# A change to a kernel

A Trainium2 kernel in raw Bass. Each change is traced through the code before it is run; then its result is given, and at the end why.

## The inputs

From the reference program:

~~~python
kernel_name = 'mk_early_fusion_d2_tok_img1024_r4_232fd7'
~~~

The reference program's inputs, by name, type and shape:

~~~text
x: float32 [16, 3, 96, 96]
txt: float32 [16, 128, 256]
L0_tok_cls_token: float32 [1, 1, 256]
L0_tok_cls_pos_embedding: float32 [1, 1, 256]
L0_tok_ln1_g: float32 [768]
L0_tok_ln1_b: float32 [768]
L0_tok_W: float32 [768, 256]
L0_tok_bias: float32 [256]
L0_tok_ln2_g: float32 [256]
L0_tok_ln2_b: float32 [256]
L0_attn_wq: float32 [256, 256]
L0_attn_wk_a: float32 [64, 256]
L0_attn_wk_b: float32 [256, 64]
L0_attn_wv_a: float32 [64, 256]
L0_attn_wv_b: float32 [256, 64]
L0_attn_wo: float32 [256, 256]
L0_ffn_w_red: float32 [256, 16]
L0_ffn_wg: float32 [8, 16]
L0_ffn_w1: float32 [8, 256, 1024]
L0_ffn_b1: float32 [8, 1024]
L0_ffn_w2: float32 [8, 1024, 256]
L0_ffn_b2: float32 [8, 256]
L1_attn_Wqk: float32 [256, 128]
L1_attn_bqk: float32 [128]
L1_attn_gamma: float32 [2, 128]
L1_attn_beta: float32 [2, 128]
L1_attn_Wv: float32 [256, 256]
L1_attn_bv: float32 [256]
L1_attn_rel_emb: float32 [32, 1]
L1_ffn_router_w: float32 [256, 8]
L1_ffn_router_b: float32 [8]
L1_ffn_w1: float32 [8, 256, 1024]
L1_ffn_b1: float32 [8, 1024]
L1_ffn_w2: float32 [8, 1024, 256]
L1_ffn_b2: float32 [8, 256]
~~~

## The kernel

This version passes the check below. Parts that the changes do not touch are left out, as marked.

~~~python
import math
from contextlib import ExitStack
import numpy as np
import concourse.bass as bass
from concourse import mybir
ALU = mybir.AluOpType
ACT = mybir.ActivationFunctionType
AX = mybir.AxisListType
F32 = mybir.dt.float32
F16 = mybir.dt.float16
F32R = mybir.dt.float32r
BF16 = mybir.dt.bfloat16
I32 = mybir.dt.int32
EPS = 1e-5
B, D = 16, 256
PATCH, HP, NTXT = 768, 6, 128
NPATCH = HP * HP
SEQ = 1 + NPATCH + NTXT
TOK = B * SEQ
TP, NT = 120, 22
PT, NPT = 2 * NPATCH, B // 2
KP = PATCH // 128
GROUPS = (range(0, 5), range(5, 11), range(11, 16), range(16, 22))
DK = D // 128
NH, HD = 16, 16
LAT = 64
MAIN, REM = 128, SEQ - 128
PAIR = 2 * SEQ
REM_B = 64
NU = NH // 2
OW = HD + 1
E, F, GD = 8, 1024, 16
FK = F // 128
RB = 6
SLOT = 128
# ... lines 36 to 41 stand in the diff
    with ExitStack() as ctx:
        def sb(name, shape, dt=F32):
            return ctx.enter_context(nc.sbuf_tensor(name, shape, dt))
        NX = 3
# ... lines 46 to 53 left out
        cls = sb("cls_rows", [B, 2, D])
# ... lines 55 to 73 left out
        ps = m.ps
# ... lines 75 to 82 left out
        with nc.Block() as block:
            @block.sync
            def _(sp):
# ... lines 86 to 93 left out
                for n, name in enumerate(("cls", "cls_pos")):
                    sp.dma_start(cls[:, n, :], d[name].to_broadcast([B, D])).then_inc(small_in, 16)
# ... lines 96 to 113 left out
                sp.dma_start(m.xs.rearrange("(p r) d -> p r d", p=128),
                             m.zero_row[:].unsqueeze(1).to_broadcast([128, SLOTS // 128, D])).then_inc(m.zero_out, 16)
                for dst, src in m.expert_loads:
                    sp.dma_start(dst, src).then_inc(m.expert_in, 16)
# ... lines 118 to 142 left out
            def _(pool):
# ... lines 144 to 155 left out
                pool.tensor_tensor(m.wq[:], m.wq[:], cos_q, ALU.mult).then_inc(rot_parts, 1)
                pool.tensor_tensor(m.wq_swap[:], m.wq_swap[:], sin_q, ALU.mult).then_inc(rot_parts, 1)
                pool.tensor_tensor(kb, kb, m.rot_cos[0:LAT, 1, :], ALU.mult).then_inc(rot_parts, 1)
                pool.tensor_tensor(kb_swap, kb_swap, m.rot_sin[0:LAT, 1, :], ALU.mult).then_inc(rot_parts, 1)
# ... lines 160 to 171 left out
            def _(dve):
# ... lines 173 to 187 left out
                def norm_patches(j):
                    if j >= NX:
                        dve.wait_ge(xp_ready, j - NX + 1)
                    dve.tensor_scalar(xn[:, j % NX, :], x[:, j, :], mv[:, j, 0:1], rstd[:, j:j + 1],
                                      ALU.subtract, ALU.mult).then_inc(xn_ready, 1)
# ... lines 193 to 201 left out
                def norm_tokens(n):
                    invert(n, std2_done, std2, rstd2, rstd2_done)
                    for j in HALVES[n]:
                        dve.scalar_tensor_tensor(tok[:, j, :], tok[:, j, :], mv2[:, j, 0:1], rows[:, 1, :],
                                                 ALU.subtract, ALU.mult).then_inc(scaled, 1)
                    if n == 0:
                        dve.wait_ge(peb_done, 1)
                    for j in HALVES[n]:
                        dve.wait_ge(scaled, j + 1)
                        dve.scalar_tensor_tensor(tok[:, j, :], tok[:, j, :], rstd2[:, j:j + 1], pe_b[:],
                                                 ALU.mult, ALU.add).then_inc(placed, 1)
# ... lines 213 to 221 left out
                for j in range(NPT):
# ... lines 223 to 227 left out
                    dve.tensor_tensor(xg[:, j % 2], ps[:, j % NX, 0:KP * PT].rearrange("p (k t) -> p k t", k=KP), gain,
                                      ALU.mult).then_inc(xg_ready, 1)
# ... lines 230 to 238 left out
def normalise(nc, sem, m, tag, source=None, source_pe=None, use_pe=None, on_sync=None, on_pool=None):
    with ExitStack() as ctx:
        def sb(name, shape, dt=F32):
            return ctx.enter_context(nc.sbuf_tensor(name + tag, shape, dt))
# ... lines 243 to 249 left out
        ps = m.ps
        XB, BANKS = 2, 4
        last_group = len(GROUPS) - 1
        with nc.Block() as block:
# ... lines 254 to 262 left out
            def _(dve):
# ... lines 264 to 277 left out
                def scale(g):
# ... lines 279 to 282 left out
                    for t in GROUPS[g]:
                        dve.tensor_scalar(m.xn[:, t, :], m.h[:, t, :], mv[:, t, 0:1], rstd[:, t:t + 1],
                                          ALU.subtract, ALU.mult).then_inc(xn_ready, 1)
# ... lines 286 to 321 left out
            def _(act):
# ... lines 323 to 326 left out
                def keep(g):
                    for t in GROUPS[g]:
                        act.wait_ge(xp_ready, t + 1)
                        act.copy(m.xT[:, :, t * TP:(t + 1) * TP],
# ... lines 331 to 334 left out
                    deviation(g + 1)
                    keep(g)
                keep(last_group)
def attend0(nc, sem, m):
# ... lines 339 to 360 stand in the diff
        LOOPS = (B - 2) // 2
        def turns(eng, step):
            step(0, 0, True, False)
            with eng.Fori(0, LOOPS) as i:
                step(i * 2 + 1, 1, False, False)
                step(i * 2 + 2, 0, False, False)
            step(B - 1, 1, False, True)
        with nc.Block() as block:
            @block.tensor
            def _(pe):
                def project_latents(t):
                    pe.wait_ge(oT_done, t)
                    for c in range(DK):
                        last = pe.matmul(ps[:, KB, 0:SEQ], m.wlat[:, c, :], m.xT[:, c, bass.ds(t * SEQ, SEQ)],
                                         start=(c == 0), stop=(c == DK - 1))
                    last.then_inc(lat_ps, 1)
                def project_q(t):
                    for n in range(DK):
                        for c in range(DK):
                            last = pe.matmul(ps[:, QB, n * SEQ:(n + 1) * SEQ], m.wq[:, c, n * 128:(n + 1) * 128],
                                             m.xT[:, c, bass.ds(t * SEQ, SEQ)], start=(c == 0), stop=(c == DK - 1))
                    last.then_inc(q_ps, 1)
                def project_k(t):
                    pe.wait_ge(lat_sb, t + 1)
                    for n in range(DK):
                        last = pe.matmul(ps[:, KB, n * SEQ:(n + 1) * SEQ], m.wkb[0:LAT, n * 128:(n + 1) * 128],
                                         lat[0:LAT, :], start=True, stop=True)
                    last.then_inc(k_ps, 1)
                def project_v(t):
                    pe.wait_ge(q_sb, t + 1)
                    pe.wait_ge(lat_sb, t + 1)
                    pe.matmul(ps[:, QB, 0:D], lat[LAT:128, 0:MAIN], m.wvb[LAT:128, :], start=True, stop=True)
                    pe.matmul(ps[0:3 * REM, QB, D:2 * D], lat3[LAT:128].rearrange("p t r -> p (t r)"),
                              m.wvb[LAT:128, :], start=True, stop=True).then_inc(v_ps, 1)
                def scores(t, n, u):
                    if u == 0:
                        pe.wait_ge(kd_ready, t + 1)
# ... lines 398 to 407 stand in the diff
                        pe.transpose(ps[:, T + n, s * 128:(s + 1) * 128], p[:, n, 0:MAIN, s], m.ident[:])
                    pe.transpose(ps[0:3 * REM, T + n, 384:512], p[:, n, MAIN:SEQ, :].rearrange("p t s -> p (t s)"),
                                 m.ident[:]).then_inc(pT_ready, 1)
                def weigh_values(t, n, u):
                    bank, at = O + u // 4, (u % 4) * 4 * OW
                    if u == 0:
                        pe.wait_ge(v_sb, t + 1)
                    if u % 4 == 0:
                        pe.wait_ge(o_norm, t * 2 + u // 4 + 1)
                    pe.wait_ge(pT_sb, t * NU + u + 1)
                    out = ps[:, bank, at:at + 4 * OW]
                    for s in range(3):
                        pe.matmul(out, pT[:, u % 2, s * 128:(s + 1) * 128], v[:, n, u, s, :],
                                  start=(u % 4 == 0 and s == 0), stop=False, skip_group_check=True)
                    last = pe.matmul(out, pT[0:3 * REM, u % 2, 384:512], vr[:, n, u].rearrange("p a w -> p (a w)"),
# ... lines 423 to 425 left out
                def turn_out(t):
                    pe.wait_ge(o_norm, t * 2 + 4)
                    for s in range(2):
                        for ab in range(2):
                            last = pe.transpose(ps[:, KB, (2 * s + ab) * 128:(2 * s + ab + 1) * 128],
                                                o[:, s, ab].rearrange("p u w -> p (u w)"), m.ident[:])
                    last.then_inc(oT_ready, 1)
# ... lines 433 to 447 stand in the diff
                            if u == 1:
                                pe.wait_ge(v_sb, t + 1)
                                project_q(t + 1)
                            if u == 2:
                                project_k(t + 1)
                            if u == 3:
                                project_v(t + 1)
                project_latents(0)
                project_q(0)
# ... lines 457 to 464 stand in the diff
            def _(dve):
                dve.memset(v[:], 0.0).then_inc(v_blank, 1)
                dve.memset(ps[:, S:S + 4, :], 0.0)
                dve.wait_ge(v_blank, 1)
                for n in range(2):
                    for s, blk in ((0, 0), (1, 1), (2, 2), (2, 3)):
                        c = blk * OW + HD
                        dve.memset(v[:, n, :, s, c:c + 1], 1.0)
                    dve.tensor_copy(vr[:, n, :, :, HD], m.rem_mask[0:3 * REM, :].unsqueeze(1)
# ... lines 474 to 480 stand in the diff
                    rps = ps[0:3 * REM, QB, D:2 * D].rearrange("p (u a w) -> p u a w", u=NU, a=2)
                    vb = v[:, n].rearrange("p u s (a w) -> p u s a w", a=4)
                    for ab in range(2):
                        dve.tensor_copy(vb[:, :, ab, ab, 0:HD], vps[:, :, ab])
                    dve.tensor_copy(vb[:, :, 2, 2:4, 0:HD], vps)
                    for s in range(2):
                        last = dve.tensor_tensor(
                            vr[:, n, :, 2 * s:2 * s + 2, 0:HD], rps,
                            m.rem_mask[0:3 * REM, 2 * s:2 * s + 2].unsqueeze(1).unsqueeze(3)
                            .to_broadcast([3 * REM, NU, 2, HD]), ALU.mult)
                    last.then_inc(v_sb, 1)
                def normalise_out(t, half):
# ... lines 493 to 496 left out
                    dve.tensor_tensor(o[:].rearrange("p s a u w -> p u (s a) w")[:, 4 * half:4 * half + 4],
                                      out[:, :, :, 0:HD],
                                      rs[:, half].unsqueeze(3).to_broadcast([128, 4, 4, HD]), ALU.mult)\
                       .then_inc(o_norm, 1)
                def keep_probs(g, n):
                    dve.wait_ge(pT_ready, g + 1)
                    dve.tensor_copy(pT[:, n], ps[:, T + n, :]).then_inc(pT_sb, 1)
                def step(t, n, first, last):
                    for u in range(NU):
                        dve.wait_ge(s_ready, t * NU + u + 1)
                        dve.tensor_reduce(nmax[:, u % 2, :], ps[:, S + u % 2, 0:3 * SEQ]
                                          .rearrange("p (s t) -> p s t", s=3), AX.X, ALU.max, negate=True)\
                           .then_inc(max_ready, 1)
                        if not (first and u == 0):
                            keep_probs(t * NU + u - 1, (u - 1) % 2)
                        if u == 1 and not first:
                            normalise_out(t - 1, 1)
                        if u == 5:
# ... lines 515 to 524 stand in the diff
                keep_probs(B * NU - 1, 1)
                normalise_out(B - 1, 1)
            @block.gpsimd
            def _(pool):
                pool.memset(qd[:], 0.0).then_inc(qd_blank, 1)
                pool.wait_ge(qd_blank, 1)
# ... lines 531 to 546 stand in the diff
                        split_heads(i * 2 + n, n)
            @block.scalar
            def _(act):
                act.sem_inc(exps_done, 2)
                act.sem_inc(o_norm, 2)
                act.sem_inc(oT_done, 2)
                def keep_latents(t):
                    act.wait_ge(lat_ps, t + 1)
                    act.copy(lat[:], ps[:, KB, 0:SEQ])
                    act.copy(lat3[LAT:128], ps[LAT:128, KB, MAIN:SEQ].unsqueeze(2).to_broadcast([LAT, REM, 3]))\
# ... lines 557 to 563 stand in the diff
                             ps[:, KB, 0:256].rearrange("p (a t) -> p a t", a=2))
                    for ab in range(2):
                        c0 = 256 + ab * (128 + REM_B)
                        last = act.copy(m.xT[:, ab, bass.ds(t * SEQ + MAIN, REM)], ps[:, KB, c0:c0 + REM])
                    last.then_inc(oT_done, 1)
                def step(t, n, first, last):
                    for u in range(NU):
                        act.wait_ge(max_ready, t * NU + u + 1)
                        for s in range(3):
                            x = act.activation(p[:, u % 2, :, s], ps[:, S + u % 2, s * SEQ:(s + 1) * SEQ], ACT.Exp,
                                               bias=nmax[:, u % 2, s:s + 1])
                        x.then_inc(exps_done, 1)
                        if u == 0 and not last:
# ... lines 577 to 583 stand in the diff
                turns(act, step)
                out_back(B - 1)
def project0_and_norm(nc, sem, m, d):
    y_ready = sem("wo_ready")
    ps = m.ps
# ... lines 589 to 594 stand in the diff
        if t >= 2:
            pe.wait_ge(h_ready, t - 1)
        for c in range(DK):
            last = pe.matmul(ps[0:TP, t % 2, 0:D], m.xT[:, c, t * TP:(t + 1) * TP], m.wo[:, c, :],
# ... lines 599 to 610 left out
def combine0_and_norm(nc, sem, m):
    gathered = [sem(f"c0_gathered_{g}") for g in range(len(GROUPS))]
    def on_pool(pool):
        for g, tiles in enumerate(GROUPS):
# ... lines 615 to 617 left out
    def source(dve, t, h_ready):
# ... lines 619 to 621 left out
        dve.scalar_tensor_tensor(m.h[:, t, :], m.back[:, t, :], m.gate[:, t:t + 1], m.h[:, t, :],
                                 ALU.mult, ALU.add).then_inc(h_ready, 1)
# ... lines 624 to 639 left out
    ps = m.ps
    normalise(nc, sem, m, "_3", use_pe=use_pe, on_sync=on_sync)
def build(nc, d, out):
    with ExitStack() as ctx:
        def sb(name, shape, dt=F32, into=ctx):
            return into.enter_context(nc.sbuf_tensor(name, shape, dt))
# ... lines 646 to 655 left out
        m.ps = ctx.enter_context(nc.psum_tensor("psum", [128, 8, 512], F32))
# ... lines 657 to 667 left out
        m.zero_out, m.attn_in, m.expert_in = kept("zero_out"), kept("attn_in"), kept("expert_in")
        m.h_in = [kept(f"h_in_{g}") for g in range(len(GROUPS))]
        m.ring_in = [kept("expert1_in_0"), kept("expert1_in_1")]
        m.w_red_in, m.router_in, m.rows_out = kept("w_red_in"), kept("router_in"), kept("rows_out")
# ... lines 672 to 677 stand in the diff
                m.wlat = sb("wlat", [128, DK, 128], into=attn)
                m.wkb = sb("wkb", [128, D], into=attn)
                m.wvb = sb("wvb", [128, D], into=attn)
                m.rem_mask = sb("rem_mask", [128, 4], into=attn)
                m.head_mask = sb("head_mask", [128, 8], into=attn)
                m.zero_row = sb("zero_row", [128, D], into=attn)
                with ExitStack() as first:
                    m.wq_swap = sb("wq_swap", [128, DK, D], into=first)
                    m.wkb_swap = sb("wkb_swap", [128, D], into=first)
                    m.rot_cos = sb("rot_cos", [128, 2, D], into=first)
                    m.rot_sin = sb("rot_sin", [128, 2, D], into=first)
                    m.attn_loads = [
# ... lines 690 to 694 left out
                        (m.rot_cos[:], d["rot_cos"].unsqueeze(0).to_broadcast([128, 2, D])),
                        (m.rot_sin[:], d["rot_sin"].unsqueeze(0).to_broadcast([128, 2, D]))]
# ... lines 697 to 727 left out
def route0(nc, sem, m, d):
    with ExitStack() as ctx:
# ... lines 730 to 744 left out
        before = tmp("before", [TP, TP])
        ones = tmp("ones_tp", [TP, TP])
# ... lines 747 to 750 left out
        first = tmp("first_max", [TP, NT])
# ... lines 752 to 768 left out
        ps = m.ps
        with nc.Block() as block:
# ... lines 771 to 780 left out
            def _(pe):
# ... lines 782 to 800 left out
                pe.matmul(ps[0:TP, 3, 0:NT * E], ones[:], oh_f, start=True, stop=True).then_inc(cnt_ps, 1)
                pe.matmul(ps[0:TP, 4, 0:NT * E], before[:], oh_f, start=True, stop=True).then_inc(rank_ps, 1)
            @block.scalar
            def _(act):
                act.wait_ge(wgsum, 1)
                act.activation(wgs[:, 1:2], wgs[:, 0:1], ACT.Sqrt).then_inc(wgrt, 1)
                act.copy(red[:], ps[0:TP, RB, 0:NT * GD]).then_inc(red_sb, 1)
                act.wait_ge(red_ps, 1)
                act.copy(redT[:], ps[:, 1, 0:3 * TP].rearrange("p (g t) -> p g t", g=3)).then_inc(red_sb, 1)
# ... lines 810 to 812 left out
            def _(dve):
                dve.memset(ones[:], 1.0)
                dve.wait_ge(tabs_in, 16 * 8)
                dve.tensor_tensor(wg2[:], wg[:], wg[:], ALU.mult).then_inc(wgsq, 1)
# ... lines 817 to 823 left out
                dve.tensor_scalar(wg2[:], wg[:], wgs[:, 3:4], None, ALU.mult).then_inc(wgn, 1)
# ... lines 825 to 827 left out
                dve.tensor_tensor(wgd[:], ps[:, 7, 64:64 + E].unsqueeze(1).to_broadcast([128, 8, E]), diag[:],
                                  ALU.mult).then_inc(wgd_sb, 1)
# ... lines 830 to 835 left out
                dve.tensor_tensor(z[:], lps, over(mx[:]), ALU.subtract).then_inc(step, 1)
# ... lines 837 to 839 left out
                dve.tensor_tensor(eq[:], eq[:], i8, ALU.mult).then_inc(step, 1)
                dve.wait_ge(step, 4)
                dve.tensor_reduce(first[:], eq[:], AX.X, ALU.min).then_inc(step, 1)
                dve.wait_ge(step, 5)
                dve.tensor_tensor(oh[:], over(first[:]), i8, ALU.is_equal).then_inc(step, 1)
# ... lines 845 to 851 left out
                dve.tensor_tensor_scan(incl[:].rearrange("p e t -> p (e t)"), keep[:].rearrange("p e t -> p (e t)"),
                                       cs[:].rearrange("p e t -> p (e t)"), 0.0, ALU.mult, ALU.add).then_inc(step, 1)
                dve.wait_ge(step, 10)
                dve.tensor_tensor(big[:], incl[:, :, NT - 1].unsqueeze(2).to_broadcast([TP, E, 21]),
                                  rows128[:].unsqueeze(1).to_broadcast([TP, E, 21]), ALU.is_gt).then_inc(step, 1)
                dve.tensor_tensor(cs[:], incl[:], cs[:], ALU.subtract).then_inc(step, 1)
# ... lines 858 to 860 left out
                dve.tensor_tensor_scan(cumt[:], ones[:, 0:E], ntile[:], 0.0, ALU.mult, ALU.add).then_inc(step, 1)
                dve.wait_ge(step, 14)
                dve.tensor_tensor(base[:], cumt[:], ntile[:], ALU.subtract).then_inc(step, 1)
                dve.wait_ge(step, 15)
                dve.tensor_scalar(base[:], base[:], float(SLOT), None, ALU.mult).then_inc(step, 1)
# ... lines 866 to 872 left out
                dve.tensor_tensor(rank[:], rank[:], oh[:], ALU.mult).then_inc(step, 1)
# ... lines 874 to 877 left out
                dve.tensor_tensor(past[:], tiles_j[:].unsqueeze(2).to_broadcast([1, SLOT_TILES, E]),
                                  cumt[0:1, :].unsqueeze(1).to_broadcast([1, SLOT_TILES, E]), ALU.is_ge).then_inc(step, 1)
# ... lines 880 to 891 left out
def experts0(nc, sem, m, d):
    with ExitStack() as ctx:
# ... lines 894 to 906 left out
        ps = m.ps
# ... lines 908 to 914 left out
        with nc.Block() as block:
            @block.sync
            def _(sp):
                sp.dma_start(b1T[:], d["b1T"]).then_inc(b_in, 16)
                sp.dma_start(b2[:], d["b2"].unsqueeze(0).to_broadcast([128, E, D])).then_inc(b_in, 16)
# ... lines 920 to 926 left out
            def _(pe):
# ... lines 928 to 966 left out
                pe.wait_ge(m.expert_in, 32 * E)
# ... lines 968 to 1033 left out
def attend1(nc, sem, m, d):
    with ExitStack() as ctx:
        def sb(name, shape, dt=F32):
            return ctx.enter_context(nc.sbuf_tensor(name, shape, dt))
        PAIRS = B // 2
        W = PAIR + REM
# ... lines 1040 to 1047 left out
        mask = sb("a1_mask", [128, W])
# ... lines 1049 to 1064 left out
        ps = m.ps
        QB, VB = 0, 2
# ... lines 1067 to 1072 left out
        with nc.Block() as block:
            @block.sync
            def _(sp):
# ... lines 1076 to 1087 left out
                for b in range(2):
                    sp.dma_start(bias[:, b * SEQ:(b + 1) * SEQ], strip(128, SEQ)).then_inc(bias_in, 16)
                    sp.dma_start(bias[64 * b:64 * b + REM, PAIR:W], strip(REM, REM)).then_inc(bias_in, 16)
# ... lines 1091 to 1094 left out
            def _(pe):
# ... lines 1096 to 1098 left out
                for p in range(PAIRS):
# ... lines 1100 to 1117 left out
                    last.then_inc(v_ps, 1)
# ... lines 1119 to 1152 left out
                pe.wait_ge(q_sb, PAIRS)
                pe.wait_ge(k_sb, PAIRS)
                pe.wait_ge(v_sb, PAIRS)
# ... lines 1156 to 1168 left out
            def _(pool):
# ... lines 1170 to 1174 left out
                for p in range(PAIRS):
                    if p >= 2:
                        pool.wait_ge(v_ps, p - 1)
                    pair = m.xT[:, :, p * PAIR:(p + 1) * PAIR].rearrange("p c (b t) -> p c b t", b=2)
                    pool.tensor_copy(xr[:, p % 2, :, :, 0:REM], pair[:, :, :, MAIN:SEQ]).then_inc(x_rem, 1)
                def find_zeros(p):
# ... lines 1181 to 1183 left out
                    pool.tensor_scalar(z[:, p % 2], y[:, p % 2], 0.0, 1e-6, ALU.is_equal, ALU.mult).then_inc(y_zero, 1)
                def apply_mask(p):
                    pool.wait_ge(recip, p + 1)
                    pool.tensor_tensor(r[:, p % 2], r[:, p % 2], mask[:], ALU.mult).then_inc(masked, 1)
# ... lines 1188 to 1193 left out
            def _(dve):
                dve.memset(ps[:, SB, :], 0.0)
                dve.wait_ge(rel_ps, 1)
                dve.tensor_scalar(relv[:], ps[:, REL, :], float(128 ** 0.5), None, ALU.mult).then_inc(rel_sb, 1)
                dve.wait_ge(w_in, 16 * 7)
                for p in range(PAIRS):
                    n, cols = p % 2, slice(p * PAIR, (p + 1) * PAIR)
                    dve.wait_ge(qk_sb, p + 1)
                    dve.tensor_scalar(q[:, cols], qk[:, n], cst[:, 1:2], cst[:, 3:4], ALU.mult, ALU.add).then_inc(q_sb, 1)
                    dve.tensor_scalar(k[:, cols], qk[:, n], cst[:, 2:3], cst[:, 4:5], ALU.mult, ALU.add).then_inc(k_sb, 1)
                    dve.wait_ge(v_ps, p + 1)
                    bank = VB + 2 * n
                    dve.tensor_tensor(v[:, p], ps[:, bank:bank + 2, :].rearrange("p k (b n) -> p (k b) n", b=2)[:, 0:3],
                                      bv[:].unsqueeze(1).to_broadcast([128, 3, D]), ALU.add).then_inc(v_sum, 1)
                dve.wait_ge(bias_in, 64)
                dve.tensor_scalar(bias[:], bias[:], 1.0 / STD, -MU / STD, ALU.mult, ALU.add).then_inc(bias_sc, 1)
                dve.wait_ge(bias_sc, 1)
                def argument(p):
# ... lines 1212 to 1215 left out
                    dve.scalar_tensor_tensor(y[:, p % 2], ps[:, SB + p % 2, 0:W], 1.0 / (SEQ * STD), bias[:],
                                             ALU.mult, ALU.add).then_inc(y_raw, 1)
# ... lines 1218 to 1222 left out
                def attention(p):
# ... lines 1224 to 1227 left out
                    dve.tensor_tensor(at[:, p % 2], gl[:, p % 2], r[:, p % 2], ALU.mult).then_inc(attn, 1)
# ... lines 1229 to 1245 left out
            def _(act):
                act.wait_ge(w_in, 16 * 7)
                for p in range(PAIRS):
                    act.wait_ge(qk_ps, p + 1)
                    if p >= 2:
                        act.wait_ge(q_sb, p - 1)
                        act.wait_ge(k_sb, p - 1)
                    act.activation(qk[:, p % 2], ps[:, QB + p % 2, 0:PAIR], ACT.Silu, bias=cst[:, 0:1]).then_inc(qk_sb, 1)
                    act.wait_ge(v_sum, p + 1)
                    act.activation(v[:, p], v[:, p], ACT.Silu).then_inc(v_sb, 1)
# ... lines 1256 to 1272 left out
def scores1(nc, sem, m):
    with ExitStack() as ctx:
# ... lines 1275 to 1280 left out
        ps = m.ps
        with nc.Block() as block:
# ... lines 1283 to 1287 left out
            def _(dve):
                def over(a):
                    return a.unsqueeze(2).to_broadcast([TP, NT, E])
                dve.tensor_tensor(z[:], ps[0:TP, RB, 0:NT * E].rearrange("p (t e) -> p t e", e=E),
                                  m.rb[:].unsqueeze(1).to_broadcast([TP, NT, E]), ALU.add).then_inc(step, 1)
# ... lines 1293 to 1295 left out
                dve.tensor_tensor(z[:], z[:], over(mx[:]), ALU.subtract).then_inc(step, 1)
# ... lines 1297 to 1302 left out
def choose1(nc, sem, m, d):
    with ExitStack() as ctx:
# ... lines 1305 to 1308 left out
        bits = tmp("bits", [TP, NB, 3], I32)
# ... lines 1310 to 1314 left out
        ones = tmp("ones_c1", [TP, TP])
        before = tmp("before_c1", [TP, TP])
# ... lines 1317 to 1329 left out
        part = tmp("row_in_tile", [TP, NT, E], F16)
# ... lines 1331 to 1341 left out
        ps = m.ps
# ... lines 1343 to 1349 left out
        with nc.Block() as block:
# ... lines 1351 to 1358 left out
            def _(dve):
                dve.memset(thr[:], 0).then_inc(init, 1)
                dve.memset(ones[:], 1.0).then_inc(init, 1)
# ... lines 1362 to 1365 left out
                with dve.Fori(0, NB // UNROLL) as i:
                    for n in range(UNROLL):
# ... lines 1368 to 1379 left out
                        dve.scalar_tensor_tensor(thr[:, n, 1:4, :], ps[0:TP, 0, 0:3 * E].rearrange("p (c e) -> p c e", e=E),
                                                 float(TOPK), cand[:].bitcast(F32), ALU.is_ge, ALU.mult).then_inc(c_ok, 1)
# ... lines 1382 to 1391 left out
                dve.tensor_scalar(need[:], ps[0:TP, 1, 0:E], -1.0, float(TOPK), ALU.mult, ALU.add).then_inc(step, 1)
                def prefix(bank, at):
                    dve.tensor_copy(cs[:], by_tile(ps[0:TP, bank, 0:NE]).rearrange("p t e -> p e t")).then_inc(step, 1)
                    dve.wait_ge(step, at + 1)
                    dve.tensor_tensor_scan(incl[:].rearrange("p e t -> p (e t)"), keep[:].rearrange("p e t -> p (e t)"),
                                           cs[:].rearrange("p e t -> p (e t)"), 0.0, ALU.mult, ALU.add).then_inc(step, 1)
                    dve.wait_ge(step, at + 2)
                    dve.tensor_tensor(cs[:], incl[:], cs[:], ALU.subtract).then_inc(step, 1)
# ... lines 1400 to 1406 left out
                dve.tensor_tensor(eq[:], eq[:], rest[:], ALU.mult).then_inc(step, 1)
# ... lines 1408 to 1411 left out
                dve.scalar_tensor_tensor(rank[:], rank[:], 1.0, gt[:], ALU.add, ALU.mult).then_inc(step, 1)
# ... lines 1413 to 1420 left out
                dve.scalar_tensor_tensor(part[:], quart[:], -128.0, rank[:], ALU.mult, ALU.add).then_inc(part_ready, 1)
# ... lines 1422 to 1425 left out
                for c in range(5):
                    dve.tensor_tensor(place[:, :, :, :, c], inq[:],
                                      rec[:, :, :, c].unsqueeze(3).to_broadcast([TP, NT, E, 4]), ALU.mult).then_inc(step, 1)
                dve.wait_ge(part_ready, 1)
                with dve.Fori(0, NT // 2) as i:
                    for n in range(2):
                        dve.wait_ge(hot_used, i * 2 + n + 1)
                        dve.tensor_tensor(hot[:, n], iota[:].unsqueeze(1).to_broadcast([TP, E, 128]),
                                          part[:, bass.ds(i * 2 + n, 1), :].rearrange("p a e -> p (a e)")
                                          .unsqueeze(2).to_broadcast([TP, E, 128]), ALU.is_equal).then_inc(hot_ready, 1)
# ... lines 1436 to 1445 left out
            def _(pool):
# ... lines 1447 to 1452 left out
                pool.tensor_tensor(left[:], m.score[:], rec[:, :, :, 2], ALU.subtract).then_inc(rec_step, 1)
# ... lines 1454 to 1456 left out
                pool.tensor_tensor(rec[:, :, :, 4], left[:], rec[:, :, :, 3], ALU.subtract).then_inc(rec_step, 1)
            @block.tensor
            def _(pe):
# ... lines 1460 to 1467 left out
                pe.matmul(ps[0:TP, 1, 0:E], ones[:], cnt[:], start=True, stop=True)
                pe.matmul(ps[0:TP, 2, 0:NE], ones[:], flat(eq), start=True, stop=True)
                pe.matmul(ps[0:TP, 3, 0:NE], before[:], flat(eq), start=True, stop=True).then_inc(tie_ps, 1)
                pe.wait_ge(step, 11)
                pe.matmul(ps[0:TP, 4, 0:NE], ones[:], flat(gt), start=True, stop=True)
# ... lines 1473 to 1485 left out
                pe.matmul(ps[:, 6, 0:E * 20], zeros[:, 0:128], zeros[:, 0:E * 20], start=False, stop=True,
                          skip_group_check=True).then_inc(found_ps, 1)
def experts1(nc, sem, m, d, out):
    with ExitStack() as ctx:
# ... lines 1490 to 1496 stand in the diff
        b1T = tmp("e1_b1T", [128, E, FK])
        b2 = tmp("e1_b2", [128, E, D])
        xT = tmp("e1_xT", [128, 2, DK, TOPK], F32R)
        h = tmp("e1_h", [128, 2, TOPK])
# ... lines 1501 to 1505 left out
        hT = [tmp(f"e1_hT_{part}", [128, FK, TOPK], F32R) for part in ("high", "low")]
# ... lines 1507 to 1510 left out
        ps = m.ps
# ... lines 1512 to 1519 left out
        with nc.Block() as block:
            @block.sync
            def _(sp):
                sp.dma_start(b1T[:], d["b1T_1"]).then_inc(b_in, 16)
                sp.dma_start(b2[:], d["b2_1"].unsqueeze(0).to_broadcast([128, E, D])).then_inc(b_in, 16)
# ... lines 1525 to 1557 left out
            def _(pe):
                w1 = ws[0][:].rearrange("p n s (c f) -> p n s c f", c=DK)
# ... lines 1560 to 1593 left out
            def _(act):
                act.sem_inc(h_high, 4)
                act.wait_ge(b_in, 32)
                def weights_high(e, n, loads):
                    act.wait_ge(w_in[n], loads * 32)
                    for w in range(2):
                        for a in range(0, WN, 2 * CH):
                            act.copy(ws[w][:, n, 0, a:a + 2 * CH], raw[w][n][:, a:a + 2 * CH]).then_inc(w_high, 1)
# ... lines 1602 to 1613 left out
            def _(dve):
# ... lines 1615 to 1618 left out
                def weights_low(e, n, w, j):
                    a = j * CH
                    dve.wait_ge(w_high, e * NS + (2 * w + j // 2 + 1))
                    dve.tensor_tensor(ws[w][:, n, 1, a:a + CH], raw[w][n][:, a:a + CH],
                                      ws[w][:, n, 0, a:a + CH].bitcast(F32), ALU.subtract).then_inc(w_low, 1)
# ... lines 1624 to 1630 left out
                def step(e, n, turn, last_expert):
# ... lines 1632 to 1639 left out
                    for s in range(NS):
# ... lines 1641 to 1648 left out
                        dve.tensor_scalar(y[:, n, s, :], ysum[:, s % 2, :], m.gate1[:, bass.ds(e * NS + s, 1)],
                                          None, ALU.mult).then_inc(y_sb, 1)
# ... lines 1651 to 1706 left out
        "bits": np.tile((np.arange(1, 4) << np.arange(28, -1, -2)[:, None]).astype(np.int32), (TP, 1, 1)),
# ... lines 1708 to 1724 left out
~~~

## The check

Each version is built for the chip and then run in the instruction-level simulator with its race detector on. The run must end, and the outputs must be finite and agree with the reference within bounds. A version can fail by a data race, a semaphore race, a deadlock, NaN or inf, wrong values, a read of memory that it has not written, or a refusal by the build. The simulator fills memory that was never written with NaN and refuses most reads of bytes that still belong to an earlier tile.

## Change 1, to the kernel above

~~~diff
--- before.py
+++ after.py
@@ -36,6 +36,7 @@
 SLOT_TILES = (TOK + E * (SLOT - 1)) // SLOT
 SLOTS = SLOT_TILES * SLOT
 TOPK = 512
+PARTS = ((0, 0), (1, 0), (0, 1))
 class Mem:
     pass
 def tokenise(nc, sem, m, d):
@@ -339,22 +340,23 @@
     with ExitStack() as ctx:
         def sb(name, shape, dt=F32):
             return ctx.enter_context(nc.sbuf_tensor(name, shape, dt))
-        q = sb("q", [128, 2, DK, SEQ])
-        k = sb("k", [128, 2, DK, SEQ])
-        kd = sb("k_by_head", [128, 2, DK, 8, SEQ])
-        qd = sb("q_rem_by_head", [128, 2, DK, 4, 2, REM_B])
+        q = sb("q", [128, 2, 2, DK, SEQ], F32R)
+        k = sb("k", [128, 2, 2, DK, SEQ], F32R)
+        kd = sb("k_by_head", [128, 2, 2, DK, 8, SEQ], F32R)
+        qd = sb("q_rem_by_head", [128, 2, 2, DK, 4, 2, REM_B], F32R)
         v = sb("v", [128, 2, NU, 3, 4 * OW])
         vr = sb("v_rem", [3 * REM, 2, NU, 4, OW])
         lat = sb("latents", [128, SEQ])
         lat3 = sb("latents_rem", [128, REM, 3])
-        p = sb("probs", [128, 2, SEQ, 3])
-        pT = sb("probs_T", [128, 2, 512])
+        room = m.w1[:, E - 1].rearrange("p c f -> p (c f)")
+        pT = room[:, 0:1024].rearrange("p (n t) -> p n t", n=2)
+        p = room[:, 1024:1024 + 6 * SEQ].rearrange("p (n t s) -> p n t s", n=2, s=3)
         nmax = sb("neg_max", [128, 2, 3])
         rs = sb("recip_sum", [128, 2, 4, 4])
         o = sb("o", [128, 2, 2, NU, HD])
-        names = ("v_blank qd_blank ones lat_ps lat_sb q_ps q_sb k_ps k_sb kd_ready qd_ready v_ps v_sb s_ready max_ready "
+        names = ("v_blank qd_blank ones lat_ps lat_sb q_ps q_high q_sb k_ps k_high k_sb kd_ready qd_ready v_ps v_sb s_ready max_ready "
                  "exps_done pT_ready pT_sb o_ready recip_ready o_norm oT_ready oT_done").split()
-        (v_blank, qd_blank, ones, lat_ps, lat_sb, q_ps, q_sb, k_ps, k_sb, kd_ready, qd_ready, v_ps, v_sb, s_ready, max_ready,
+        (v_blank, qd_blank, ones, lat_ps, lat_sb, q_ps, q_high, q_sb, k_ps, k_high, k_sb, kd_ready, qd_ready, v_ps, v_sb, s_ready, max_ready,
          exps_done, pT_ready, pT_sb, o_ready, recip_ready, o_norm, oT_ready, oT_done) = (sem("a0_" + n) for n in names)
         ps = m.ps
         S, T, O, QB, KB = 0, 2, 4, 6, 7
@@ -398,10 +400,14 @@
                         pe.wait_ge(qd_ready, t + 1)
                     pe.wait_ge(exps_done, t * NU + u + 1)
                     c, pr = u // 4, u % 4
-                    pe.matmul(ps[:, S + u % 2, 0:2 * SEQ], q[:, n, c, 0:MAIN],
-                              kd[:, n, c, 2 * pr:2 * pr + 2].rearrange("p h t -> p (h t)"), start=True, stop=True)
-                    pe.matmul(ps[:, S + u % 2, 2 * SEQ:3 * SEQ], qd[:, n, c, pr].rearrange("p a t -> p (a t)"),
-                              k[:, n, c, :], start=True, stop=True).then_inc(s_ready, 1)
+                    for i, (a, b) in enumerate(PARTS):
+                        pe.matmul(ps[:, S + u % 2, 0:2 * SEQ], q[:, n, a, c, 0:MAIN],
+                                  kd[:, n, b, c, 2 * pr:2 * pr + 2].rearrange("p h t -> p (h t)"),
+                                  start=(i == 0), stop=(i == 2))
+                    for i, (a, b) in enumerate(PARTS):
+                        last = pe.matmul(ps[:, S + u % 2, 2 * SEQ:3 * SEQ], qd[:, n, a, c, pr].rearrange("p a t -> p (a t)"),
+                                         k[:, n, b, c, :], start=(i == 0), stop=(i == 2))
+                    last.then_inc(s_ready, 1)
                 def turn_probs(g, n):
                     pe.wait_ge(exps_done, g + 3)
                     for s in range(3):
@@ -433,15 +439,15 @@
                 def step(t, n, first, last):
                     for u in range(NU):
                         scores(t, n, u)
+                        if not (first and u == 0):
+                            turn_probs(t * NU + u - 1, (u - 1) % 2)
+                        if u == 5 and not first:
+                            pe.wait_ge(k_sb, t + 1 if last else t + 2)
+                            turn_out(t - 1)
                         if u >= 2:
                             weigh_values(t, n, u - 2)
                         elif not first:
                             weigh_values(t - 1, 1 - n, u + 6)
-                        if not (first and u == 0):
-                            turn_probs(t * NU + u - 1, (u - 1) % 2)
-                        if u == 4 and not first:
-                            pe.wait_ge(k_sb, t + 1 if last else t + 2)
-                            turn_out(t - 1)
                         if not last:
                             if u == 0:
                                 project_latents(t + 1)
@@ -457,8 +463,8 @@
                 project_k(0)
                 project_v(0)
                 turns(pe, step)
+                turn_probs(B * NU - 1, 1)
                 weigh_values(B - 1, 1, NU - 2)
-                turn_probs(B * NU - 1, 1)
                 weigh_values(B - 1, 1, NU - 1)
                 turn_out(B - 1)
             @block.vector
@@ -474,7 +480,14 @@
                                     .to_broadcast([3 * REM, NU, 4])).then_inc(ones, 1)
                 def keep_k(t, n):
                     dve.wait_ge(k_ps, t + 1)
-                    dve.tensor_copy(k[:, n], ps[:, KB, 0:DK * SEQ].rearrange("p (c t) -> p c t", c=DK)).then_inc(k_sb, 1)
+                    kps = ps[:, KB, 0:DK * SEQ].rearrange("p (c t) -> p c t", c=DK)
+                    dve.tensor_copy(k[:, n, 0], kps).then_inc(k_high, 1)
+                    dve.wait_ge(k_high, t + 1)
+                    dve.tensor_tensor(k[:, n, 1], kps, k[:, n, 0].bitcast(F32), ALU.subtract).then_inc(k_sb, 1)
+                def keep_q_low(t, n):
+                    dve.wait_ge(q_high, t + 1)
+                    dve.tensor_tensor(q[:, n, 1], ps[:, QB, 0:DK * SEQ].rearrange("p (c t) -> p c t", c=DK),
+                                      q[:, n, 0].bitcast(F32), ALU.subtract).then_inc(q_sb, 1)
                 def keep_v(t, n):
                     dve.wait_ge(v_ps, t + 1)
                     vps = ps[:, QB, 0:D].rearrange("p (u a w) -> p u a w", u=NU, a=2)
@@ -515,10 +528,12 @@
                             normalise_out(t, 0)
                         if not last:
                             if u == 2:
+                                keep_q_low(t + 1, 1 - n)
                                 keep_k(t + 1, 1 - n)
                             if u == 3:
                                 keep_v(t + 1, 1 - n)
                 dve.wait_ge(ones, 2)
+                keep_q_low(0, 0)
                 keep_k(0, 0)
                 keep_v(0, 0)
                 turns(dve, step)
@@ -531,16 +546,19 @@
                 def split_heads(t, n):
                     mask = m.head_mask[:]
                     pool.wait_ge(k_sb, t + 1)
-                    for c in range(DK):
-                        last = pool.tensor_tensor(kd[:, n, c], k[:, n, c].unsqueeze(1).to_broadcast([128, 8, SEQ]),
-                                                  mask.unsqueeze(2).to_broadcast([128, 8, SEQ]), ALU.mult)
+                    for part in range(2):
+                        for c in range(DK):
+                            last = pool.tensor_tensor(
+                                kd[:, n, part, c], k[:, n, part, c].bitcast(F32).unsqueeze(1).to_broadcast([128, 8, SEQ]),
+                                mask.unsqueeze(2).to_broadcast([128, 8, SEQ]), ALU.mult)
                     last.then_inc(kd_ready, 1)
                     pool.wait_ge(q_sb, t + 1)
-                    for c in range(DK):
-                        last = pool.tensor_tensor(
-                            qd[:, n, c, :, :, 0:REM].rearrange("p u a t -> p (u a) t"),
-                            q[:, n, c, MAIN:SEQ].unsqueeze(1).to_broadcast([128, 8, REM]),
-                            mask.unsqueeze(2).to_broadcast([128, 8, REM]), ALU.mult)
+                    for part in range(2):
+                        for c in range(DK):
+                            last = pool.tensor_tensor(
+                                qd[:, n, part, c, :, :, 0:REM].rearrange("p u a t -> p (u a) t"),
+                                q[:, n, part, c, MAIN:SEQ].bitcast(F32).unsqueeze(1).to_broadcast([128, 8, REM]),
+                                mask.unsqueeze(2).to_broadcast([128, 8, REM]), ALU.mult)
                     last.then_inc(qd_ready, 1)
                 with pool.Fori(0, B // 2) as i:
                     for n in range(2):
@@ -557,7 +575,7 @@
                        .then_inc(lat_sb, 1)
                 def keep_q(t, n):
                     act.wait_ge(q_ps, t + 1)
-                    act.copy(q[:, n], ps[:, QB, 0:DK * SEQ].rearrange("p (c t) -> p c t", c=DK)).then_inc(q_sb, 1)
+                    act.copy(q[:, n, 0], ps[:, QB, 0:DK * SEQ].rearrange("p (c t) -> p c t", c=DK)).then_inc(q_high, 1)
                 def out_back(t):
                     act.wait_ge(oT_ready, t + 1)
                     act.copy(m.xT[:, :, bass.ds(t * SEQ, MAIN)],
@@ -577,7 +595,7 @@
                             keep_latents(t + 1)
                         if u == 1 and not last:
                             keep_q(t + 1, 1 - n)
-                        if u == 5 and not first:
+                        if u == 6 and not first:
                             out_back(t - 1)
                 keep_latents(0)
                 keep_q(0, 0)
@@ -589,6 +607,7 @@
     def on_sync(sp, h_ready, xn_ready):
         sp.dma_start(m.w_red[:], d["w_red"].rearrange("(c p) n -> p c n", p=128)).then_inc(m.w_red_in, 16)
         sp.wait_ge(m.zero_out, 16)
+        sp.dma_start(*m.late_expert_load).then_inc(m.expert_in, 16)
         for e in range(E):
             sp.dma_start(m.w2[:, e], d["w2"][e].rearrange("(c p) n -> p c n", p=128)).then_inc(m.expert_in, 16)
     def source_pe(pe, t, h_ready):
@@ -672,6 +691,7 @@
         with ExitStack() as layer0:
             m.w1 = sb("w1", [128, E, DK, F], into=layer0)
             m.expert_loads = [(m.w1[:, e], chunked(d["w1"][e])) for e in range(E)]
+            m.expert_loads, m.late_expert_load = m.expert_loads[:-1], m.expert_loads[-1]
             m.wo = sb("wo", [128, DK, D], into=layer0)
             with ExitStack() as attn:
                 m.wq = sb("wq", [128, DK, D], into=attn)
@@ -1490,7 +1510,6 @@
         def tmp(name, shape, dt=F32):
             return ctx.enter_context(nc.sbuf_tensor(name, shape, dt))
         NS = TOPK // 128
-        PARTS = ((0, 0), (1, 0), (0, 1))
         WN = DK * F
         CH = WN // NS
         assert WN == FK * D
~~~

### Trace

1. The hunks in diff order.
- `PARTS` becomes module-level, and the last hunk deletes one line of `experts1`.
- `q`, `k`, `kd`, `qd` gain a part axis and become F32R.
- `p` and `pT` move into `m.w1[:, E - 1]`.
- Semaphores `q_high` and `k_high` are added.
- `scores` issues three matmuls per product into bank S.
- PE `step` puts `turn_probs` before `weigh_values`, and `turn_out` moves from u=4 to u=5. The tail is reordered the same way.
- DVE `keep_k` splits in two, and `keep_q_low` is new.
- Pool `split_heads` loops over parts.
- ACT `keep_q` writes part 0, and `out_back` moves to u=6.
- The load of expert 7's w1 moves to `project0_and_norm`.

2. Does the `PARTS` move leave a name unbound? The module constant is defined before every function. `NS`, `WN` and `CH` stay in `experts1`. Closed.

3. Does `room` fit? SEQ = 1+36+128 = 165. `m.w1[:, 7]` holds 2·1024 = 2048 floats. `pT` takes 0..1023 and `p` takes 1024..2013. Both have the old shapes, [128,2,512] and [128,2,165,3], with no overlap.

4. Who else writes expert 7's bytes? `m.expert_loads[:-1]` leaves e = 0..6 to `tokenise`, so a load still in flight never touches `room`. The right-hand tuple is evaluated before the names are rebound, so the late load is the real e=7 pair. It is issued in the next block, where the `m.w2` loads also begin. `expert_in` reaches (7+1+8)·16 = 256, and the printed wait is `32 * E` = 256. Could an earlier partial wait exist in the lines left out? None is printed.

5. Space per partition. Growth is q 2640, k 2640, kd 21120 and qd 8192, so 34592 B. Removed are p 3960 and pT 4096. Net is +26536 B.
- `attend0` afterwards: 5280+5280+42240+16384+13056+4352+660+444+24+128+2048 = 89896.
- w1 is 65536, wo 2048 and the attention weights with masks and zero row 6192.
- If `xT` (21120), `h` (22528) and an identity (512) are resident, the sum is 207832 against about 212992.
- Several declarations are left out, so the total is not proven. The printed part fits.

6. `scores`. Bank S+u%2 takes columns 0:330 as one group of three, closed by `i == 2`, then 330:495 as a second group. The second `start` clears bits for the whole bank, and the Trainium skill's PSUM page says it clears bits, not data. The first group is already complete, so it keeps its sums. The terms are high·high, low·high and high·low, and only low·low is dropped, so values should remain near fp32.

7. Are the F32R operands legal? Both operands of each matmul are F32R. ACT writes `q` part 0 from PSUM. DVE writes the low parts with one PSUM input and one SBUF input, the latter read through `.bitcast(F32)` as in `weights_low`. Pool reads only SBUF. `pool.memset(qd[:], 0.0)` now has an F32R output, and the moving width 165 is odd. The Trainium skill does not say whether either is restricted, so this stays a build risk.

8. q path. At step t, u=1, PE runs `project_q(t+1)` after `v_sb >= t+1`. ACT copies and raises `q_high` to t+2. DVE at u=2 waits `q_high >= t+2`, subtracts, and raises `q_sb` to t+2. PE `project_v(t+1)` at u=3 waits `q_sb >= t+2` before rewriting QB, so it covers both readers. First trip: DVE calls `keep_q_low(0,0)` before `keep_k(0,0)`, while PE places `project_k(0)` ahead of `project_v(0)`, so there is no cycle.

9. Could the new q writes overtake readers of slot 1-n? Its last readers are `scores(t-1, ...)` and `split_heads(t-1)`. PE passed `qd_ready >= t` before those scores, and `q_ps` for t+1 comes after them on PE. The chain covers ACT directly and DVE through `q_high`. For `k`, `k_ps` gives the same order. Pool starts on kd slot 1-n only after `k_sb >= t+2`, later still.

10. k path. The high copy raises `k_high` to t+1, DVE waits for it, then subtracts and raises `k_sb`. The same-engine read-after-write has its semaphore. `split_heads` reads both parts after `k_sb`, and q's after `q_sb`.

11. Reordered PE: is pT overwritten too early? `keep_probs(g)` writes slot g%2 after `pT_ready >= g+1`. In PE trip g+1, `turn_probs(g)` now precedes `weigh(g-1)`, but the reader of that slot is `weigh(g-2)`, issued in trip g. Matmuls complete in program order per the Trainium skill's TensorE page. For g=127, `weigh` of unit 125 is already behind, and 126 uses slot 0. T banks: `turn_probs(g)` needs exp g, which needs max g, computed after `keep_probs(g-2)`. That also closes.

12. p slot: exp g follows `scores(g)`, which is after `turn_probs(g-2)` on PE. Closed.

13. Is `o` overwritten before `turn_out(t-1)` reads it? At u=5 PE runs `turn_out(t-1)` and then `weigh_values(t, n, 3)`. Its wait `o_norm >= 2t+2` is met by two initial plus 2t norms, the last being `normalise_out(t-1, 1)` at DVE u=1. DVE's `normalise_out(t, 0)` at u=5 consumes the unit 0..3 sums. The `o_ready` lines are left out, but those sums finish only with weigh 3, after `turn_out`.

14. KB and deadlock. PE at u=5 waits `k_sb >= t+2`, met by DVE at u=2. DVE at u=2 needs `k_ps`, and PE reaches `project_k` after `turn_probs(8t+1)` and `weigh(t,0)`, whose `pT_sb >= 8t+1` came at DVE u=1. ACT `out_back(t-1)` at u=6 needs `oT_ready >= t`, given at PE u=5. Next trip's `project_latents(t+2)` waits `oT_done >= t+2`, that is t out_backs plus two. Last step, t=15: the wait is `k_sb >= 16`, met by 16 keeps. No cycle appears.

15. Weighing. The riskiest new access is DVE rewriting `o` near the delayed `turn_out`, and placing `turn_out` ahead of `weigh_values` closes it. The q and k parts are ordered by `q_high`, `k_high`, `q_sb` and `k_sb`. What remains is the build: F32R memset, odd width 165, and space. No printed line makes any of these fail, so the forecast is a pass with a build refusal as the main alternative.

Verdict before the run: it passes the check (chance of passing: 62 in 100).

### Result

The version was refused by the build.

~~~text
AssertionError: memset: ap has dtype dt.float32r, which MEMSET cannot write (the compiler back end fails NEFF generation with NCC_IXCG864, an ISA check); memset a float32 bitcast of the access pattern instead, ap.bitcast(dt.float32), which fills it with the constant's float32 bits (a float32r matmul truncates the low 12 mantissa bits of whatever the tile holds)
  line 1741, in kernel: build(nc, d, out)
  line 721, in build: attend0(nc, sem, m)
  line 542, in attend0: @block.gpsimd
  line 544, in _: pool.memset(qd[:], 0.0).then_inc(qd_blank, 1)
~~~

## Trying a fix

Step 7 of the trace named this line and left it open as a build risk. The message settles it: MEMSET cannot write dt.float32r, which `qd` became. `pool.memset(qd[:], 0.0)` needs a float32 view; F32R operands must remain for `scores`. No other printed memset targets an F32R tensor.

~~~diff
--- before.py
+++ after.py
@@ -542,5 +542,5 @@
             @block.gpsimd
             def _(pool):
-                pool.memset(qd[:], 0.0).then_inc(qd_blank, 1)
+                pool.memset(qd[:].bitcast(F32), 0.0).then_inc(qd_blank, 1)
                 pool.wait_ge(qd_blank, 1)
                 def split_heads(t, n):
~~~

The memset now writes the same bytes through the float32 view that the message itself proposes, and zero has the same bits in both dtypes, so the padding columns stay zero. No semaphore count or allocation changes. The refusal may have hidden a second one: the F32R product with `k` has an odd moving width of 165, and the printed space total is close to the limit with declarations left out. A pass is still more likely than not. Chance of passing: 64 in 100.

The patched version was refused by the build.

~~~text
DOES NOT COMPILE: (Matmult: I-734)Source Kernel "kernel:"File "kernel.py",line 408 [INTERNAL_ERROR] [NCC_IXCG864] ISA check failed
 6# 0x000055FAFEB3E59B in bin/walrus_driver
[cut]
~~~

### A second try, on top of the first

The first fault is gone: the build passes the memset, and a second refusal that it hid now shows. The message is cut and names only a Matmult, line 408 and a failed ISA check, not the field. Counting from the hunk header `+400`, line 408 is `last = pe.matmul(...)` in `scores`, the product of `qd` and `k`. Line 404, also F32R, moves 330 columns; line 408 moves SEQ = 165, an odd number. The odd count, which step 7 left open, is thus the likely cause: change 1 turned that product from F32 to F32R. A repair needs an even moving width and an equal output width. A 166th column of `k`, written once, supplies both; column 495 of bank S is free. Splitting 165 would leave an odd piece.

~~~diff
--- before.py
+++ after.py
@@ -342,5 +342,5 @@
             return ctx.enter_context(nc.sbuf_tensor(name, shape, dt))
         q = sb("q", [128, 2, 2, DK, SEQ], F32R)
-        k = sb("k", [128, 2, 2, DK, SEQ], F32R)
+        k = sb("k", [128, 2, 2, DK, SEQ + 1], F32R)
         kd = sb("k_by_head", [128, 2, 2, DK, 8, SEQ], F32R)
         qd = sb("q_rem_by_head", [128, 2, 2, DK, 4, 2, REM_B], F32R)
@@ -406,5 +406,5 @@
                                   start=(i == 0), stop=(i == 2))
                     for i, (a, b) in enumerate(PARTS):
-                        last = pe.matmul(ps[:, S + u % 2, 2 * SEQ:3 * SEQ], qd[:, n, a, c, pr].rearrange("p a t -> p (a t)"),
+                        last = pe.matmul(ps[:, S + u % 2, 2 * SEQ:3 * SEQ + 1], qd[:, n, a, c, pr].rearrange("p a t -> p (a t)"),
                                          k[:, n, b, c, :], start=(i == 0), stop=(i == 2))
                     last.then_inc(s_ready, 1)
@@ -471,4 +471,5 @@
             def _(dve):
                 dve.memset(v[:], 0.0).then_inc(v_blank, 1)
+                dve.memset(k[:].bitcast(F32), 0.0).then_inc(ones, 1)
                 dve.memset(ps[:, S:S + 4, :], 0.0)
                 dve.wait_ge(v_blank, 1)
@@ -482,7 +483,8 @@
                     dve.wait_ge(k_ps, t + 1)
                     kps = ps[:, KB, 0:DK * SEQ].rearrange("p (c t) -> p c t", c=DK)
-                    dve.tensor_copy(k[:, n, 0], kps).then_inc(k_high, 1)
+                    dve.tensor_copy(k[:, n, 0, :, 0:SEQ], kps).then_inc(k_high, 1)
                     dve.wait_ge(k_high, t + 1)
-                    dve.tensor_tensor(k[:, n, 1], kps, k[:, n, 0].bitcast(F32), ALU.subtract).then_inc(k_sb, 1)
+                    dve.tensor_tensor(k[:, n, 1, :, 0:SEQ], kps, k[:, n, 0, :, 0:SEQ].bitcast(F32),
+                                      ALU.subtract).then_inc(k_sb, 1)
                 def keep_q_low(t, n):
                     dve.wait_ge(q_high, t + 1)
@@ -533,5 +535,5 @@
                             if u == 3:
                                 keep_v(t + 1, 1 - n)
-                dve.wait_ge(ones, 2)
+                dve.wait_ge(ones, 3)
                 keep_q_low(0, 0)
                 keep_k(0, 0)
@@ -550,5 +552,6 @@
                         for c in range(DK):
                             last = pool.tensor_tensor(
-                                kd[:, n, part, c], k[:, n, part, c].bitcast(F32).unsqueeze(1).to_broadcast([128, 8, SEQ]),
+                                kd[:, n, part, c],
+                                k[:, n, part, c, 0:SEQ].bitcast(F32).unsqueeze(1).to_broadcast([128, 8, SEQ]),
                                 mask.unsqueeze(2).to_broadcast([128, 8, SEQ]), ALU.mult)
                     last.then_inc(kd_ready, 1)
~~~

All F32R moving widths in `scores` become even, 330 and 166, and the output ends at column 496 of 512. The pad is zero, its memset is counted by `ones >= 3` before any `keep_k`, and the softmax still reads only 495 columns. The tensor grows by 32 bytes per partition. The remaining risks are a different ISA rule behind the cut message, such as the odd element offset of `q` at c = 1, and a race not yet reached. Chance of passing: 77 in 100.

The patched version passed the check.

The run confirms that the build accepts both repairs and the space, and that order and values hold in the simulator; the patched version was not run on a chip. The patch cures the fault and keeps the split, at a cost of 32 bytes per partition. The padding also made the row step and offsets of `k` even, so no run tested the width of 166 alone, and the odd width as cause stays likely.

## Why change 1 failed

Two build rules decide the case. The first message gives one: MEMSET cannot write float32r, whatever the fill value. The memset is not in the diff; it was legal while `qd` took the default `dt=F32`, and a memset writes in the dtype of its access pattern, which is that of the tile unless it is bitcast.

The second message gives no rule beyond a failed ISA check on a Matmult. The runs bear out this much: the F32R product of `qd` and `k` is refused with 165 moving columns out of rows of 165, and accepted with 166 out of rows of 166. An even moving count is the likely rule. An even start of the moving operand is not separated from it: the pad also moved the second chunk of `k` in each part from an odd element offset to an even one, while the second part and slot were at even offsets already. An odd start of the stationary operand is no fault: `q[:, n, a, c, 0:MAIN]` keeps one and passed. Before the change both products were F32, and the width of 165 built.

On a chip. The build refuses this version, so no program exists and nothing reaches a chip.

The trace in hindsight. Step 7 reached both places: the F32R output of the memset and the odd moving width 165. Step 15 then forecast a pass because no printed line makes either fail. The risks were named but given too little weight, since nothing printed supported them as legal. No visible memset in the passing kernel is shown to write a tile declared F32R; the `ws` tiles, whose declaration is left out but which are read through `.bitcast(F32)`, are written by `act.copy` and `tensor_tensor`. Two unsupported forms in one change should have brought the chance below even.

Step 15 also kept space as a risk. The patched version fits with 32 bytes per partition more, so space was no fault. The orders that steps 8 to 14 traced for `q`, `k`, `pT`, `o` and bank KB held in the run of the patched version. Step 5's sums recount correctly: 34592 − 8056 = 26536, and 207832 for the residents assumed.

To carry over. When a change gives an existing tile the dtype F32R, revisit every unchanged instruction that writes it, a memset above all: MEMSET cannot write float32r, so memset a float32 bitcast of the access pattern. Then check each matmul that reads it: an odd moving width that built in F32 may be refused, and a zeroed pad column makes it even.
